# A change to a kernel

A Trainium2 kernel in Tile. Each change is traced through the code before it is run; then its result is given, and at the end why.

## The inputs

The reference program's inputs, by name, type and shape:

~~~text
x: float32 [16, 112, 512]
ctx_2048: float32 [16, 375, 512]
mask_BxS2_bf1: bool [16, 375]
L0_xattn_Wq: float32 [512, 512]
L0_xattn_Wk: float32 [512, 512]
L0_xattn_Wv: float32 [512, 512]
L0_xattn_Wo: float32 [512, 512]
L0_xattn_ln_gamma: float32 [512]
L0_xattn_ln_beta: float32 [512]
L0_xattn_gate: float32 [1]
L1_xattn_ln1_w: float32 [512]
L1_xattn_ln1_b: float32 [512]
L1_xattn_ln2_w: float32 [512]
L1_xattn_ln2_b: float32 [512]
L1_xattn_maa_x: float32 [512]
L1_xattn_maa_w1: float32 [512, 160]
L1_xattn_maa_w2: float32 [5, 32, 512]
L1_xattn_maa_stack: float32 [1, 5, 512]
L1_xattn_time_decay: float32 [512]
L1_xattn_td_w1: float32 [512, 64]
L1_xattn_td_w2: float32 [64, 512]
L1_xattn_u: float32 [32, 16, 1]
L1_xattn_Wr: float32 [512, 512]
L1_xattn_Wk: float32 [512, 512]
L1_xattn_Wv: float32 [512, 512]
L1_xattn_Wg: float32 [512, 512]
L1_xattn_Wo: float32 [512, 512]
L1_xattn_gn_w: float32 [512]
L1_xattn_gn_b: float32 [512]
L1_xattn_ffn_maa_k: float32 [512]
L1_xattn_ffn_maa_r: float32 [512]
L1_xattn_Wfk: float32 [512, 512]
L1_xattn_Wfr: float32 [512, 512]
L1_xattn_Wfv: float32 [512, 512]
~~~

## The kernel

This version passes the check below.

~~~python
from contextlib import ExitStack
import concourse.bass as bass
import concourse.tile as tile
from concourse import mybir
from concourse._compat import with_exitstack
F32 = mybir.dt.float32
U8 = mybir.dt.uint8
AF = mybir.ActivationFunctionType
ALU = mybir.AluOpType
PSUM = bass.MemoryType.PSUM
P = 128
B, T, D, S = 16, 112, 512, 375
H0, HD = 16, 32
NC = D // P
SC, NSC = 125, 3
GB = 4
NG = B // GB
N = GB * T
NS = 16
HC = P // NS
DM, DD, NF = 32, 64, 5
EPS = 1e-5
BIG = 1e30
(R_G0, R_B0, R_W1, R_B1, R_W2, R_B2, R_MX, R_MS, R_TD, R_U, R_GW, R_GB, R_FK, R_FR, R_GATE) = (
    0, 1, 2, 3, 4, 5, 6, 7, 12, 13, 14, 15, 16, 17, 18)
NR = 19
C_ID, C_MEAN, C_GMEAN, C_GSUM, C_WIN, C_SEL = 0, 128, 256, 384, 512, 760
NCONST = C_SEL + NS * P
@with_exitstack
def xattn_rwkv_kernel(ctx: ExitStack, tc: tile.TileContext, ins: dict, out: bass.AP):
    nc = tc.nc
    keep = ctx.enter_context(tc.tile_pool(name="keep", bufs=1))
    consts = keep.tile([P, NCONST], F32, name="consts")
    vecs = keep.tile([P, NR, NC], F32, name="vecs")
    st01 = keep.tile([P, 2, NC, B], F32, name="st01")
    s0 = keep.tile([P, NC, NS, B], F32, name="s0")
    eps = keep.tile([P, 1], F32, name="eps")
    tgate = keep.tile([P, 1], F32, name="tgate")
    ident = consts[:, C_ID : C_ID + P]
    mean_w = consts[:, C_MEAN : C_MEAN + P]
    gmean_w = consts[:, C_GMEAN : C_GMEAN + P]
    gsum_w = consts[:, C_GSUM : C_GSUM + P]
    def vec(row, c):
        return vecs[:, row, c : c + 1]
    nc.sync.dma_start(consts, ins["consts"])
    nc.sync.dma_start(vecs, ins["vecs"])
    nc.vector.memset(eps, EPS)
    nc.scalar.activation(tgate, vec(R_GATE, 0), AF.Tanh)
    def weights(pool, name, engine):
        w = pool.tile([P, NC, D], F32, name=name)
        engine.dma_start(w, ins[name])
        return w
    xg = []
    for g in range(NG):
        xt = keep.tile([P, NC, N], F32, name=f"x_{g}")
        xg.append(xt)
    w1 = ctx.enter_context(tc.tile_pool(name="w1", bufs=1))
    late = {}
    with ExitStack() as c0:
        w0 = c0.enter_context(tc.tile_pool(name="w0", bufs=1))
        grp = c0.enter_context(tc.tile_pool(name="grp", bufs=1))
        ctxp = c0.enter_context(tc.tile_pool(name="ctxp", bufs=2))
        kvp = c0.enter_context(tc.tile_pool(name="kvp", bufs=2))
        hp = c0.enter_context(tc.tile_pool(name="hp", bufs=3))
        sm = c0.enter_context(tc.tile_pool(name="sm", bufs=3))
        ps_mm = c0.enter_context(tc.tile_pool(name="ps_mm", bufs=2, space=PSUM))
        ps_s = c0.enter_context(tc.tile_pool(name="ps_s", bufs=2, space=PSUM))
        ps_t = c0.enter_context(tc.tile_pool(name="ps_t", bufs=2, space=PSUM))
        ps_o = c0.enter_context(tc.tile_pool(name="ps_o", bufs=2, space=PSUM))
        def load_context(b):
            raw = ctxp.tile([SC, NSC, D], F32, tag="ctx", name=f"ctx_{b}")
            nc.sync.dma_start(raw, ins["ctx"][b].rearrange("(c p) d -> p c d", p=SC))
            return raw
        wq = weights(w0, "wq", nc.sync)
        nc.sync.dma_start(xg[0], ins["x"][:, :, 0:N])
        raws = {0: load_context(0)}
        wk = weights(w0, "wk", nc.sync)
        wv = weights(w0, "wv", nc.sync)
        mrow_u8 = w0.tile([T, B * S], U8, name="mrow_u8")
        nc.gpsimd.dma_start(mrow_u8, ins["mask_row"].partition_broadcast(T))
        mcol_u8 = w0.tile([SC, B * NSC], U8, name="mcol_u8")
        nc.gpsimd.dma_start(mcol_u8, ins["mask_col"])
        mcol = w0.tile([SC, B * NSC], F32, name="mcol")
        nc.vector.tensor_copy(mcol, mcol_u8)
        wo = weights(w0, "wo", nc.gpsimd)
        nc.gpsimd.dma_start(st01, ins["st01"])
        nc.gpsimd.dma_start(s0, ins["s0"])
        def normalise(b):
            raw = raws[b]
            st = sm.tile([SC, NSC, 6], F32, tag="st", name=f"st_{b}")
            mv = sm.tile([SC, NSC, 2], F32, tag="mv", name=f"mv_{b}")
            for c in range(NSC):
                nc.vector.bn_stats(st[:, c, :], raw[:, c, :])
                nc.vector.bn_aggr(mv[:, c, :], st[:, c, :])
            rs = sm.tile([SC, NSC], F32, tag="rs", name=f"rs_{b}")
            nc.scalar.activation(rs, mv[:, :, 1], AF.Sqrt, bias=eps[:SC])
            nc.vector.reciprocal(rs, rs)
            for c in range(NSC):
                nc.vector.tensor_scalar(
                    raw[:, c, :], raw[:, c, :], mv[:, c, 0:1], rs[:, c : c + 1],
                    ALU.subtract, ALU.mult,
                )
        def keys_values(b):
            raw = raws.pop(b)
            aT = ctxp.tile([P, NC, S], F32, tag="aT", name=f"aT_{b}", bufs=1)
            for k in range(NC):
                pt = ps_mm.tile([P, 512], F32, tag="mm", name=f"pa_{b}_{k}")
                for c in range(NSC):
                    nc.tensor.transpose(
                        pt[:, c * SC : (c + 1) * SC], raw[:, c, k * P : (k + 1) * P],
                        ident[:SC, :SC],
                    )
                nc.scalar.activation(
                    aT[:, k, :], pt[:, :S], AF.Identity, bias=vec(R_B0, k), scale=vec(R_G0, k)
                )
            kT = kvp.tile([P, NC, S], F32, tag="kT", name=f"kT_{b}")
            for m in range(NC):
                pk = ps_mm.tile([P, 512], F32, tag="mm", name=f"pk_{b}_{m}")
                for k in range(NC):
                    nc.tensor.matmul(
                        pk[:, :S], wk[:, k, m * P : (m + 1) * P], aT[:, k, :],
                        start=(k == 0), stop=(k == NC - 1),
                    )
                nc.scalar.copy(kT[:, m, :], pk[:, :S])
            v = kvp.tile([SC, NSC, H0, HD + 1], F32, tag="v", name=f"v_{b}")
            for c in range(NSC):
                pv = ps_mm.tile([SC, D], F32, tag="mm", name=f"pv_{b}_{c}")
                for k in range(NC):
                    nc.tensor.matmul(
                        pv, aT[:, k, c * SC : (c + 1) * SC], wv[:, k, :],
                        start=(k == 0), stop=(k == NC - 1),
                    )
                mc = mcol[:, b * NSC + c : b * NSC + c + 1]
                nc.vector.tensor_scalar(
                    v[:, c, :, 0:HD], pv.rearrange("p (h d) -> p h d", d=HD), mc, None, ALU.mult
                )
                nc.gpsimd.tensor_copy(v[:, c, :, HD], mc.broadcast_to([SC, H0]))
            return kT, v
        def queries(g):
            qT = grp.tile([P, NC, N], F32, tag="qT", name=f"qT_{g}")
            for m in range(NC):
                pq = ps_mm.tile([P, 512], F32, tag="mm", name=f"pq_{g}_{m}")
                for k in range(NC):
                    nc.tensor.matmul(
                        pq[:, :N], wq[:, k, m * P : (m + 1) * P], xg[g][:, k, :],
                        start=(k == 0), stop=(k == NC - 1),
                    )
                nc.scalar.activation(qT[:, m, :], pq[:, :N], AF.Copy, scale=-(HD ** -0.5))
            return qT
        def attention(b, qT, kT, v, oT):
            t0 = (b % GB) * T
            mb = hp.tile([T, S], F32, tag="mb", name=f"mb_{b}", bufs=2)
            nc.gpsimd.tensor_scalar(
                mb, mrow_u8[:, b * S : (b + 1) * S], -BIG, BIG, ALU.mult, ALU.add
            )
            o = kvp.tile([T, D], F32, tag="o", name=f"o_{b}")
            prob, probT, po = {}, {}, {}
            def scores(h):
                m, r = h // 4, 32 * (h % 4)
                pss = ps_s.tile([T, 512], F32, tag="s", name=f"ps_{b}_{h}")
                nc.tensor.matmul(
                    pss[:, :S], qT[r : r + HD, m, t0 : t0 + T], kT[r : r + HD, m, :],
                    start=True, stop=True,
                )
                sc = hp.tile([T, S], F32, tag="sc", name=f"sc_{b}_{h}")
                mn = sm.tile([T, 1], F32, tag="mn", name=f"mn_{b}_{h}")
                nc.vector.tensor_tensor_reduce(
                    sc, pss[:, :S], mb, 1.0, 3.0e38, ALU.add, ALU.min, mn
                )
                pr = hp.tile([T, S], F32, tag="pr", name=f"pr_{b}_{h}")
                nc.scalar.activation(pr, sc, AF.Exp, bias=mn, scale=-1.0)
                prob[h] = pr
            def transposed(h):
                pr = prob.pop(h)
                pt = ps_t.tile([SC, NSC, T], F32, tag="t", name=f"pt_{b}_{h}")
                for c in range(NSC):
                    nc.tensor.transpose(
                        pt[:, c, :], pr[:, c * SC : (c + 1) * SC], ident[:T, :T]
                    )
                prT = hp.tile([SC, NSC, T], F32, tag="prT", name=f"prT_{b}_{h}")
                nc.vector.tensor_copy(prT, pt)
                probT[h] = prT
            def outputs(h):
                prT = probT.pop(h)
                half, hh = h // 8, h % 8
                if hh == 0:
                    po[half] = ps_o.tile([T, 8, HD + 1], F32, tag="o", name=f"po_{b}_{half}")
                for c in range(NSC):
                    nc.tensor.matmul(
                        po[half][:, hh, :], prT[:, c, :], v[:, c, h, :],
                        start=(c == 0), stop=(c == NSC - 1),
                    )
                if hh == 7:
                    rd = sm.tile([T, 8], F32, tag="rd", name=f"rd_{b}_{half}")
                    nc.vector.reciprocal(rd, po[half][:, :, HD])
                    nc.vector.tensor_tensor(
                        o[:, half * 256 : (half + 1) * 256].rearrange("p (h d) -> p h d", d=HD),
                        po[half][:, :, 0:HD],
                        rd.unsqueeze(2).broadcast_to([T, 8, HD]),
                        ALU.mult,
                    )
            for i in range(H0 + 3):
                if i < H0:
                    scores(i)
                if 0 <= i - 2 < H0:
                    transposed(i - 2)
                if 0 <= i - 3 < H0:
                    outputs(i - 3)
            pt = ps_mm.tile([P, NC, T], F32, tag="mm", name=f"pot_{b}")
            for m in range(NC):
                nc.tensor.transpose(pt[:, m, :], o[:, m * P : (m + 1) * P], ident[:T, :T])
            nc.scalar.copy(oT[:, :, t0 : t0 + T], pt)
        def project(g, oT):
            for m in range(NC):
                pp = ps_mm.tile([P, 512], F32, tag="mm", name=f"pp_{g}_{m}")
                for k in range(NC):
                    nc.tensor.matmul(
                        pp[:, :N], wo[:, k, m * P : (m + 1) * P], oT[:, k, :],
                        start=(k == 0), stop=(k == NC - 1),
                    )
                nc.vector.scalar_tensor_tensor(
                    xg[g][:, m, :], pp[:, :N], tgate, xg[g][:, m, :], ALU.mult, ALU.add
                )
        normalise(0)
        for b in range(B):
            g = b // GB
            if b % GB == 0:
                qT = queries(g)
                oT = grp.tile([P, NC, N], F32, tag="oT", name=f"oT_{g}")
                if g + 1 < NG:
                    nc.sync.dma_start(xg[g + 1], ins["x"][:, :, (g + 1) * N : (g + 2) * N])
            if b + 1 < B:
                raws[b + 1] = load_context(b + 1)
                normalise(b + 1)
            kT, v = keys_values(b)
            attention(b, qT, kT, v, oT)
            if b % GB == GB - 1:
                project(g, oT)
            if b == 1:
                maa1 = w1.tile([P, NC, NF * DM], F32, name="maa1")
                nc.gpsimd.dma_start(maa1, ins["maa1"])
                maa2a = w1.tile([4 * DM, D], F32, name="maa2a")
                nc.gpsimd.dma_start(maa2a, ins["maa2"][0 : 4 * DM, :])
                maa2b = w1.tile([DM, D], F32, name="maa2b")
                nc.gpsimd.dma_start(maa2b, ins["maa2"][4 * DM : NF * DM, :])
                td1 = w1.tile([P, NC, DD], F32, name="td1")
                nc.gpsimd.dma_start(td1, ins["td1"])
                td2 = w1.tile([DD, D], F32, name="td2")
                nc.gpsimd.dma_start(td2, ins["td2"])
                for name in ("wk1", "wv1", "wr1", "wg1"):
                    late[name] = weights(w1, name, nc.gpsimd)
    w2 = ctx.enter_context(tc.tile_pool(name="w2", bufs=1))
    act = ctx.enter_context(tc.tile_pool(name="act", bufs=1))
    tmp = ctx.enter_context(tc.tile_pool(name="tmp", bufs=3))
    rec = ctx.enter_context(tc.tile_pool(name="rec", bufs=2))
    ps_mm = ctx.enter_context(tc.tile_pool(name="ps_mm1", bufs=3, space=PSUM))
    ps_b = ctx.enter_context(tc.tile_pool(name="ps_b", bufs=2, space=PSUM))
    ps_a = ctx.enter_context(tc.tile_pool(name="ps_a", bufs=1, space=PSUM))
    for name in ("wo1", "wfk", "wfr", "wfv"):
        late[name] = weights(w2, name, nc.sync)
    gn_w = lambda c: vec(R_GW, c)
    gn_b = lambda c: vec(R_GB, c)
    def mm_tile(name):
        return ps_mm.tile([P, N], F32, tag="mm", name=name)
    def inverse_std(var, name):
        r = tmp.tile([P, N], F32, tag="rstd", name=name, bufs=1)
        nc.scalar.activation(r, var, AF.Sqrt, bias=eps)
        nc.vector.reciprocal(r, r)
        return r
    def layer_norm(src, dst, sq, rw, rb, name):
        mean = mm_tile(f"{name}_mean")
        for c in range(NC):
            nc.tensor.matmul(mean, mean_w, src[:, c, :], start=(c == 0), stop=(c == NC - 1))
        nc.vector.tensor_tensor(
            dst, src, mean.unsqueeze(1).broadcast_to([P, NC, N]), ALU.subtract
        )
        var = mm_tile(f"{name}_var")
        for c in range(NC):
            nc.scalar.activation(sq[:, c, :], dst[:, c, :], AF.Square)
            nc.tensor.matmul(var, mean_w, sq[:, c, :], start=(c == 0), stop=(c == NC - 1))
        r = inverse_std(var, f"{name}_r")
        for c in range(NC):
            nc.vector.tensor_tensor(dst[:, c, :], dst[:, c, :], r, ALU.mult)
            nc.scalar.activation(
                dst[:, c, :], dst[:, c, :], AF.Identity, bias=vec(rb, c), scale=vec(rw, c)
            )
    def token_shift(a, dst, which, g):
        a3 = a.rearrange("p c (b t) -> p (c b) t", t=T)
        d3 = dst.rearrange("p c (b t) -> p (c b) t", t=T)
        nc.vector.tensor_tensor(
            d3[:, :, 1:T], a3[:, :, 0 : T - 1], a3[:, :, 1:T], ALU.subtract
        )
        nc.vector.tensor_tensor(
            dst.rearrange("p c (b t) -> p c b t", t=T)[:, :, :, 0],
            st01[:, which, :, g * GB : (g + 1) * GB],
            a.rearrange("p c (b t) -> p c b t", t=T)[:, :, :, 0],
            ALU.subtract,
        )
    def matmul4(w, m, rhs, name):
        ps = mm_tile(name)
        for k in range(NC):
            nc.tensor.matmul(
                ps, w[:, k, m * P : (m + 1) * P], rhs[:, k, :],
                start=(k == 0), stop=(k == NC - 1),
            )
        return ps
    def recurrence(g, c, kT, wT, vT, rT):
        k_c, w_c, v_c, r_c = kT[:, c, :], wT[:, c, :], vT[:, c, :], rT[:, c, :]
        ruk = tmp.tile([P, N], F32, tag="tmp", name=f"ruk_{g}_{c}")
        nc.vector.scalar_tensor_tensor(ruk, r_c, vec(R_U, c), k_c, ALU.mult, ALU.mult)
        p_ruk = mm_tile(f"pruk_{g}_{c}")
        nc.tensor.matmul(p_ruk, gsum_w, ruk, start=True, stop=True)
        own = tmp.tile([P, N], F32, tag="tmp", name=f"own_{g}_{c}")
        nc.vector.tensor_tensor(own, p_ruk, v_c, ALU.mult)
        acc = ps_a.tile([P, N], F32, tag="acc", name=f"acc_{g}_{c}")
        k_prev = k_c.rearrange("p (b t) -> p b t", t=T)[:, :, 0 : T - 1]
        pending = []
        def summed(j, st):
            for e in range(2):
                lo = C_WIN + (NS - 1 - (j + e)) * HC
                nc.tensor.matmul(
                    acc, consts[:, lo : lo + P], st[:, e, :],
                    start=(j + e == 0), stop=(j + e == NS - 1),
                )
        for j in range(0, NS, 2):
            vb = ps_b.tile([P, 2, 512], F32, tag="vb", name=f"vb_{g}_{c}_{j}")
            kv = rec.tile([P, 2, N], F32, tag="kv", name=f"kv_{g}_{c}_{j}")
            st = rec.tile([P, 2, N], F32, tag="st", name=f"st_{g}_{c}_{j}")
            kv4 = kv.rearrange("p e (b t) -> p e b t", t=T)
            nc.scalar.copy(kv4[:, :, :, 0], s0[:, c, j : j + 2, g * GB : (g + 1) * GB])
            for e in range(2):
                at = C_SEL + (j + e) * P
                nc.tensor.matmul(
                    vb[:, e, :N], consts[:, at : at + P], v_c, start=True, stop=True
                )
                nc.vector.tensor_tensor(
                    kv4[:, e, :, 1:T],
                    vb[:, e, :N].rearrange("p (b t) -> p b t", t=T)[:, :, 0 : T - 1],
                    k_prev,
                    ALU.mult,
                )
                nc.vector.tensor_tensor_scan(
                    st[:, e, :], w_c, kv[:, e, :], 0.0, ALU.mult, ALU.add
                )
            nc.gpsimd.tensor_tensor(
                st, st, r_c.unsqueeze(1).broadcast_to([P, 2, N]), ALU.mult
            )
            pending.append((j, st))
            if len(pending) > 1:
                summed(*pending.pop(0))
        summed(*pending.pop(0))
        nc.vector.tensor_tensor(k_c, acc, own, ALU.add)
    for g in range(NG):
        x = xg[g]
        xa = act.tile([P, NC, N], F32, tag="xa", name=f"xa_{g}")
        sx = act.tile([P, NC, N], F32, tag="sx", name=f"sx_{g}")
        mix = act.tile([P, NC, N], F32, tag="mix", name=f"sq_{g}")
        layer_norm(x, xa, mix, R_W1, R_B1, f"ln1_{g}")
        token_shift(xa, sx, 1, g)
        mix = act.tile([P, NC, N], F32, tag="mix", name=f"mx_{g}")
        for c in range(NC):
            nc.vector.scalar_tensor_tensor(
                mix[:, c, :], sx[:, c, :], vec(R_MX, c), xa[:, c, :], ALU.mult, ALU.add
            )
        th_a = tmp.tile([4 * DM, N], F32, tag="th_a", name=f"tha_{g}", bufs=1)
        th_b = tmp.tile([DM, N], F32, tag="th_b", name=f"thb_{g}", bufs=1)
        for lo, th in ((0, th_a), (4 * DM, th_b)):
            rows = th.shape[0]
            ps = mm_tile(f"pth_{g}_{lo}")
            for k in range(NC):
                nc.tensor.matmul(
                    ps[:rows, :], maa1[:, k, lo : lo + rows], mix[:, k, :],
                    start=(k == 0), stop=(k == NC - 1),
                )
            nc.scalar.activation(th, ps[:rows, :], AF.Tanh)
        def mixed(f):
            xm = act.tile([P, NC, N], F32, tag="mix", name=f"xm_{g}_{f}")
            for c in range(NC):
                ps = mm_tile(f"pxm_{g}_{f}_{c}")
                cols = slice(c * P, (c + 1) * P)
                if f < 4:
                    rows = slice(f * DM, (f + 1) * DM)
                    nc.tensor.matmul(ps, maa2a[rows, cols], th_a[rows, :], start=True, stop=True)
                else:
                    nc.tensor.matmul(ps, maa2b[:, cols], th_b, start=True, stop=True)
                nc.vector.scalar_tensor_tensor(
                    xm[:, c, :], ps, vec(R_MS + f, c), sx[:, c, :], ALU.add, ALU.mult
                )
                nc.gpsimd.tensor_tensor(xm[:, c, :], xm[:, c, :], xa[:, c, :], ALU.add)
            return xm
        def state_like(tag):
            return act.tile([P, NC, N], F32, tag=tag, name=f"{tag}_{g}")
        kT, wT, vT, rT, gT = (state_like(t) for t in ("k", "w", "v", "r", "g"))
        xm = mixed(0)
        for m in range(NC):
            nc.scalar.copy(kT[:, m, :], matmul4(late["wk1"], m, xm, f"pk1_{g}_{m}"))
        xm = mixed(1)
        pd = mm_tile(f"pd_{g}")
        for k in range(NC):
            nc.tensor.matmul(
                pd[:DD, :], td1[:, k, :], xm[:, k, :], start=(k == 0), stop=(k == NC - 1)
            )
        thd = tmp.tile([DD, N], F32, tag="tmp", name=f"thd_{g}")
        nc.scalar.activation(thd, pd[:DD, :], AF.Tanh)
        w4 = wT.rearrange("p c (b t) -> p c b t", t=T)
        nc.vector.memset(w4[:, :, :, 0], 0.0)
        for m in range(NC):
            pw = mm_tile(f"pw_{g}_{m}")
            nc.tensor.matmul(pw, td2[:, m * P : (m + 1) * P], thd, start=True, stop=True)
            ew = tmp.tile([P, N], F32, tag="tmp", name=f"ew_{g}_{m}")
            nc.scalar.activation(ew, pw, AF.Exp, bias=vec(R_TD, m))
            nc.scalar.activation(
                w4[:, m, :, 1:T],
                ew.rearrange("p (b t) -> p b t", t=T)[:, :, 0 : T - 1],
                AF.Exp, scale=-1.0,
            )
        xm = mixed(2)
        for m in range(NC):
            nc.scalar.copy(vT[:, m, :], matmul4(late["wv1"], m, xm, f"pv1_{g}_{m}"))
        xm = mixed(3)
        for m in range(NC):
            nc.scalar.copy(rT[:, m, :], matmul4(late["wr1"], m, xm, f"pr1_{g}_{m}"))
        xm = mixed(4)
        for m in range(NC):
            ps = matmul4(late["wg1"], m, xm, f"pg1_{g}_{m}")
            nc.scalar.activation(gT[:, m, :], ps, AF.Sigmoid)
            nc.vector.tensor_tensor(gT[:, m, :], ps, gT[:, m, :], ALU.mult)
        for c in range(NC):
            recurrence(g, c, kT, wT, vT, rT)
        oT = kT
        for c in range(NC):
            mean = mm_tile(f"gm_{g}_{c}")
            nc.tensor.matmul(mean, gmean_w, oT[:, c, :], start=True, stop=True)
            nc.vector.tensor_tensor(oT[:, c, :], oT[:, c, :], mean, ALU.subtract)
            sq = tmp.tile([P, N], F32, tag="tmp", name=f"gsq_{g}_{c}")
            nc.scalar.activation(sq, oT[:, c, :], AF.Square)
            var = mm_tile(f"gv_{g}_{c}")
            nc.tensor.matmul(var, gmean_w, sq, start=True, stop=True)
            r = inverse_std(var, f"gr_{g}_{c}")
            nc.vector.tensor_tensor(oT[:, c, :], oT[:, c, :], r, ALU.mult)
            nc.scalar.activation(
                oT[:, c, :], oT[:, c, :], AF.Identity, bias=gn_b(c), scale=gn_w(c)
            )
            nc.gpsimd.tensor_tensor(oT[:, c, :], oT[:, c, :], gT[:, c, :], ALU.mult)
        for m in range(NC):
            ps = matmul4(late["wo1"], m, oT, f"po1_{g}_{m}")
            nc.vector.tensor_tensor(x[:, m, :], ps, x[:, m, :], ALU.add)
        xc = act.tile([P, NC, N], F32, tag="xa", name=f"xc_{g}")
        sx2 = act.tile([P, NC, N], F32, tag="sx", name=f"sx2_{g}")
        mix = act.tile([P, NC, N], F32, tag="mix", name=f"sq2_{g}")
        layer_norm(x, xc, mix, R_W2, R_B2, f"ln2_{g}")
        token_shift(xc, sx2, 0, g)
        mixes = []
        for tag, row in (("mix", R_FK), ("v", R_FR)):
            xm = act.tile([P, NC, N], F32, tag=tag, name=f"xf_{g}_{row}")
            for c in range(NC):
                nc.vector.scalar_tensor_tensor(
                    xm[:, c, :], sx2[:, c, :], vec(row, c), xc[:, c, :], ALU.mult, ALU.add
                )
            mixes.append(xm)
        kk, rr = state_like("w"), state_like("r")
        for m in range(NC):
            nc.scalar.activation(
                kk[:, m, :], matmul4(late["wfk"], m, mixes[0], f"pfk_{g}_{m}"), AF.Relu
            )
            nc.gpsimd.tensor_tensor(kk[:, m, :], kk[:, m, :], kk[:, m, :], ALU.mult)
        for m in range(NC):
            nc.scalar.activation(
                rr[:, m, :], matmul4(late["wfr"], m, mixes[1], f"pfr_{g}_{m}"), AF.Sigmoid
            )
        for m in range(NC):
            ps = matmul4(late["wfv"], m, kk, f"pfv_{g}_{m}")
            nc.vector.tensor_tensor(rr[:, m, :], ps, rr[:, m, :], ALU.mult)
            nc.vector.tensor_tensor(x[:, m, :], x[:, m, :], rr[:, m, :], ALU.add)
            nc.sync.dma_start(out[:, m, g * N : (g + 1) * N], x[:, m, :])
def _constants():
    import numpy as np
    c = np.zeros((P, NCONST), np.float32)
    i = np.arange(P)
    by_i, by_j = i // NS, i % HC
    c[:, C_ID : C_ID + P] = np.eye(P, dtype=np.float32)
    c[:, C_MEAN : C_MEAN + P] = 1.0 / D
    c[:, C_GMEAN : C_GMEAN + P] = (by_j[:, None] == by_j[None, :]) / NS
    c[:, C_GSUM : C_GSUM + P] = by_i[:, None] == by_j[None, :]
    c[i, C_WIN + (NS - 1) * HC + by_i] = 1.0
    for j in range(NS):
        sel = (by_j[:, None] == by_i[None, :]) & (i[:, None] // HC == j)
        c[:, C_SEL + j * P : C_SEL + (j + 1) * P] = sel
    return c
def _layout(inp):
    import numpy as np
    a = {k: np.asarray(v) for k, v in inp.items()}
    L0, L1 = "L0_xattn_", "L1_xattn_"
    def chunks(m):
        return m.reshape(NC, P, -1).transpose(1, 0, 2)
    perm = np.arange(D).reshape(NC, HC, NS).transpose(0, 2, 1).reshape(-1)
    ctx, mask = a["ctx_2048"], a["mask_BxS2_bf1"].view(np.uint8)
    rows = [a[L0 + "ln_gamma"], a[L0 + "ln_beta"], a[L1 + "ln1_w"], a[L1 + "ln1_b"],
            a[L1 + "ln2_w"], a[L1 + "ln2_b"], a[L1 + "maa_x"], *a[L1 + "maa_stack"][0],
            a[L1 + "time_decay"], a[L1 + "u"].reshape(-1), a[L1 + "gn_w"][perm], a[L1 + "gn_b"][perm],
            a[L1 + "ffn_maa_k"], a[L1 + "ffn_maa_r"], np.repeat(a[L0 + "gate"], D)]
    d = {
        "consts": _constants(),
        "vecs": np.stack(rows).reshape(NR, NC, P).transpose(2, 0, 1),
        "x": chunks(a["x"].reshape(B * T, D).T),
        "ctx": ctx,
        "mask_row": mask.reshape(-1),
        "mask_col": mask.reshape(B, NSC, SC).transpose(2, 0, 1).reshape(SC, B * NSC),
        "st01": ctx[:, 0:2].reshape(B, 2, NC, P).transpose(3, 1, 2, 0),
        "s0": ctx[:, 2 : 2 + NS].reshape(B, NC, P, NS).transpose(2, 1, 3, 0),
        "maa1": chunks(a[L1 + "maa_w1"]),
        "maa2": a[L1 + "maa_w2"].reshape(NF * DM, D),
        "td1": chunks(a[L1 + "td_w1"]),
        "td2": a[L1 + "td_w2"],
    }
    for name, src in (("wq", L0 + "Wq"), ("wk", L0 + "Wk"), ("wv", L0 + "Wv"), ("wo", L0 + "Wo"),
                      ("wk1", L1 + "Wk"), ("wv1", L1 + "Wv"), ("wr1", L1 + "Wr"),
                      ("wg1", L1 + "Wg"), ("wo1", L1 + "Wo"), ("wfk", L1 + "Wfk"),
                      ("wfr", L1 + "Wfr"), ("wfv", L1 + "Wfv")):
        w = a[src].T
        if name in ("wv1", "wg1"):
            w = w[:, perm]
        elif name == "wo1":
            w = w[perm]
        d[name] = chunks(w)
    return {k: np.ascontiguousarray(v) for k, v in d.items()}
def kernel(**inputs):
    import numpy as np
    import concourse.bacc as bacc
    from concourse.bass_utils import run_bass_kernel_spmd
    nc = bacc.Bacc("TRN2", target_bir_lowering=False, num_devices=1)
    arrays, ins = {}, {}
    for name, a in _layout(inputs).items():
        arrays[f"in_{name}"] = a
        ins[name] = nc.dram_tensor(
            f"in_{name}", a.shape, mybir.dt.from_np(a.dtype), kind="ExternalInput"
        ).ap()
    out = nc.dram_tensor("out_0", (P, NC, B * T), F32, kind="ExternalOutput").ap()
    with tile.TileContext(nc) as tc:
        xattn_rwkv_kernel(tc, ins, out)
    r = run_bass_kernel_spmd(nc, [arrays], core_ids=[0])
    got = r.results[0]["out_0"]
    return np.ascontiguousarray(got.transpose(2, 1, 0).reshape(B, T, D))
~~~

## The check

Each version is built for the chip and then run in the instruction-level simulator with its race detector on. The run must end, and the outputs must be finite and agree with the reference within bounds. A version can fail by a data race, a semaphore race, a deadlock, NaN or inf, wrong values, a read of memory that it has not written, or a refusal by the build. The simulator fills memory that was never written with NaN and refuses most reads of bytes that still belong to an earlier tile. Tile gives a tile its slot at its first write; tiles of one tag take their slots in the order in which the code first writes them, while other ready work may be reordered; a deadlock over slots is found when the kernel is built.

## Change 1, to the kernel above

~~~diff
--- before.py
+++ after.py
@@ -20,12 +20,13 @@
 HC = P // NS
 DM, DD, NF = 32, 64, 5
 EPS = 1e-5
-BIG = 1e30
+BIG = 3e38
 (R_G0, R_B0, R_W1, R_B1, R_W2, R_B2, R_MX, R_MS, R_TD, R_U, R_GW, R_GB, R_FK, R_FR, R_GATE) = (
     0, 1, 2, 3, 4, 5, 6, 7, 12, 13, 14, 15, 16, 17, 18)
 NR = 19
 C_ID, C_MEAN, C_GMEAN, C_GSUM, C_WIN, C_SEL = 0, 128, 256, 384, 512, 760
-NCONST = C_SEL + NS * P
+C_HEAD = C_SEL + NS * P
+NCONST = C_HEAD + NC * P
 @with_exitstack
 def xattn_rwkv_kernel(ctx: ExitStack, tc: tile.TileContext, ins: dict, out: bass.AP):
     nc = tc.nc
@@ -61,12 +62,11 @@
         grp = c0.enter_context(tc.tile_pool(name="grp", bufs=1))
         ctxp = c0.enter_context(tc.tile_pool(name="ctxp", bufs=2))
         kvp = c0.enter_context(tc.tile_pool(name="kvp", bufs=2))
-        hp = c0.enter_context(tc.tile_pool(name="hp", bufs=3))
+        hp = c0.enter_context(tc.tile_pool(name="hp", bufs=4))
         sm = c0.enter_context(tc.tile_pool(name="sm", bufs=3))
         ps_mm = c0.enter_context(tc.tile_pool(name="ps_mm", bufs=2, space=PSUM))
-        ps_s = c0.enter_context(tc.tile_pool(name="ps_s", bufs=2, space=PSUM))
+        ps_s = c0.enter_context(tc.tile_pool(name="ps_s", bufs=4, space=PSUM))
         ps_t = c0.enter_context(tc.tile_pool(name="ps_t", bufs=2, space=PSUM))
-        ps_o = c0.enter_context(tc.tile_pool(name="ps_o", bufs=2, space=PSUM))
         def load_context(b):
             raw = ctxp.tile([SC, NSC, D], F32, tag="ctx", name=f"ctx_{b}")
             nc.sync.dma_start(raw, ins["ctx"][b].rearrange("(c p) d -> p c d", p=SC))
@@ -78,13 +78,23 @@
         wv = weights(w0, "wv", nc.sync)
         mrow_u8 = w0.tile([T, B * S], U8, name="mrow_u8")
         nc.gpsimd.dma_start(mrow_u8, ins["mask_row"].partition_broadcast(T))
-        mcol_u8 = w0.tile([SC, B * NSC], U8, name="mcol_u8")
-        nc.gpsimd.dma_start(mcol_u8, ins["mask_col"])
-        mcol = w0.tile([SC, B * NSC], F32, name="mcol")
-        nc.vector.tensor_copy(mcol, mcol_u8)
         wo = weights(w0, "wo", nc.gpsimd)
         nc.gpsimd.dma_start(st01, ins["st01"])
         nc.gpsimd.dma_start(s0, ins["s0"])
+        def load_recurrent():
+            maa1 = w1.tile([P, NC, NF * DM], F32, name="maa1")
+            nc.gpsimd.dma_start(maa1, ins["maa1"])
+            maa2a = w1.tile([4 * DM, D], F32, name="maa2a")
+            nc.gpsimd.dma_start(maa2a, ins["maa2"][0 : 4 * DM, :])
+            maa2b = w1.tile([DM, D], F32, name="maa2b")
+            nc.gpsimd.dma_start(maa2b, ins["maa2"][4 * DM : NF * DM, :])
+            td1 = w1.tile([P, NC, DD], F32, name="td1")
+            nc.gpsimd.dma_start(td1, ins["td1"])
+            td2 = w1.tile([DD, D], F32, name="td2")
+            nc.gpsimd.dma_start(td2, ins["td2"])
+            late.update(maa1=maa1, maa2a=maa2a, maa2b=maa2b, td1=td1, td2=td2)
+            for name in ("wk1", "wv1", "wr1", "wg1"):
+                late[name] = weights(w1, name, nc.gpsimd)
         def normalise(b):
             raw = raws[b]
             st = sm.tile([SC, NSC, 6], F32, tag="st", name=f"st_{b}")
@@ -100,10 +110,11 @@
                     raw[:, c, :], raw[:, c, :], mv[:, c, 0:1], rs[:, c : c + 1],
                     ALU.subtract, ALU.mult,
                 )
-        def keys_values(b):
+        kTs, vs, qTs, oTs = {}, {}, {}, {}
+        def context_units(b):
             raw = raws.pop(b)
             aT = ctxp.tile([P, NC, S], F32, tag="aT", name=f"aT_{b}", bufs=1)
-            for k in range(NC):
+            def turn(k):
                 pt = ps_mm.tile([P, 512], F32, tag="mm", name=f"pa_{b}_{k}")
                 for c in range(NSC):
                     nc.tensor.transpose(
@@ -113,8 +124,9 @@
                 nc.scalar.activation(
                     aT[:, k, :], pt[:, :S], AF.Identity, bias=vec(R_B0, k), scale=vec(R_G0, k)
                 )
-            kT = kvp.tile([P, NC, S], F32, tag="kT", name=f"kT_{b}")
-            for m in range(NC):
+            kTs[b] = kT = kvp.tile([P, NC, S], F32, tag="kT", name=f"kT_{b}")
+            vs[b] = v = kvp.tile([SC, NSC, D], F32, tag="v", name=f"v_{b}")
+            def key(m):
                 pk = ps_mm.tile([P, 512], F32, tag="mm", name=f"pk_{b}_{m}")
                 for k in range(NC):
                     nc.tensor.matmul(
@@ -122,23 +134,25 @@
                         start=(k == 0), stop=(k == NC - 1),
                     )
                 nc.scalar.copy(kT[:, m, :], pk[:, :S])
-            v = kvp.tile([SC, NSC, H0, HD + 1], F32, tag="v", name=f"v_{b}")
-            for c in range(NSC):
+            def value(c):
                 pv = ps_mm.tile([SC, D], F32, tag="mm", name=f"pv_{b}_{c}")
                 for k in range(NC):
                     nc.tensor.matmul(
                         pv, aT[:, k, c * SC : (c + 1) * SC], wv[:, k, :],
                         start=(k == 0), stop=(k == NC - 1),
                     )
-                mc = mcol[:, b * NSC + c : b * NSC + c + 1]
-                nc.vector.tensor_scalar(
-                    v[:, c, :, 0:HD], pv.rearrange("p (h d) -> p h d", d=HD), mc, None, ALU.mult
-                )
-                nc.gpsimd.tensor_copy(v[:, c, :, HD], mc.broadcast_to([SC, H0]))
-            return kT, v
-        def queries(g):
-            qT = grp.tile([P, NC, N], F32, tag="qT", name=f"qT_{g}")
-            for m in range(NC):
+                nc.scalar.copy(v[:, c, :], pv)
+            def turn2(k):
+                turn(k)
+                turn(k + 1)
+            return (
+                [lambda k=k: turn2(k) for k in (0, 2)]
+                + [lambda m=m: key(m) for m in range(NC)]
+                + [lambda c=c: value(c) for c in range(NSC)]
+            )
+        def query_units(g):
+            qTs[g] = qT = grp.tile([P, NC, N], F32, tag="qT", name=f"qT_{g}", bufs=2)
+            def query(m):
                 pq = ps_mm.tile([P, 512], F32, tag="mm", name=f"pq_{g}_{m}")
                 for k in range(NC):
                     nc.tensor.matmul(
@@ -146,72 +160,10 @@
                         start=(k == 0), stop=(k == NC - 1),
                     )
                 nc.scalar.activation(qT[:, m, :], pq[:, :N], AF.Copy, scale=-(HD ** -0.5))
-            return qT
-        def attention(b, qT, kT, v, oT):
-            t0 = (b % GB) * T
-            mb = hp.tile([T, S], F32, tag="mb", name=f"mb_{b}", bufs=2)
-            nc.gpsimd.tensor_scalar(
-                mb, mrow_u8[:, b * S : (b + 1) * S], -BIG, BIG, ALU.mult, ALU.add
-            )
-            o = kvp.tile([T, D], F32, tag="o", name=f"o_{b}")
-            prob, probT, po = {}, {}, {}
-            def scores(h):
-                m, r = h // 4, 32 * (h % 4)
-                pss = ps_s.tile([T, 512], F32, tag="s", name=f"ps_{b}_{h}")
-                nc.tensor.matmul(
-                    pss[:, :S], qT[r : r + HD, m, t0 : t0 + T], kT[r : r + HD, m, :],
-                    start=True, stop=True,
-                )
-                sc = hp.tile([T, S], F32, tag="sc", name=f"sc_{b}_{h}")
-                mn = sm.tile([T, 1], F32, tag="mn", name=f"mn_{b}_{h}")
-                nc.vector.tensor_tensor_reduce(
-                    sc, pss[:, :S], mb, 1.0, 3.0e38, ALU.add, ALU.min, mn
-                )
-                pr = hp.tile([T, S], F32, tag="pr", name=f"pr_{b}_{h}")
-                nc.scalar.activation(pr, sc, AF.Exp, bias=mn, scale=-1.0)
-                prob[h] = pr
-            def transposed(h):
-                pr = prob.pop(h)
-                pt = ps_t.tile([SC, NSC, T], F32, tag="t", name=f"pt_{b}_{h}")
-                for c in range(NSC):
-                    nc.tensor.transpose(
-                        pt[:, c, :], pr[:, c * SC : (c + 1) * SC], ident[:T, :T]
-                    )
-                prT = hp.tile([SC, NSC, T], F32, tag="prT", name=f"prT_{b}_{h}")
-                nc.vector.tensor_copy(prT, pt)
-                probT[h] = prT
-            def outputs(h):
-                prT = probT.pop(h)
-                half, hh = h // 8, h % 8
-                if hh == 0:
-                    po[half] = ps_o.tile([T, 8, HD + 1], F32, tag="o", name=f"po_{b}_{half}")
-                for c in range(NSC):
-                    nc.tensor.matmul(
-                        po[half][:, hh, :], prT[:, c, :], v[:, c, h, :],
-                        start=(c == 0), stop=(c == NSC - 1),
-                    )
-                if hh == 7:
-                    rd = sm.tile([T, 8], F32, tag="rd", name=f"rd_{b}_{half}")
-                    nc.vector.reciprocal(rd, po[half][:, :, HD])
-                    nc.vector.tensor_tensor(
-                        o[:, half * 256 : (half + 1) * 256].rearrange("p (h d) -> p h d", d=HD),
-                        po[half][:, :, 0:HD],
-                        rd.unsqueeze(2).broadcast_to([T, 8, HD]),
-                        ALU.mult,
-                    )
-            for i in range(H0 + 3):
-                if i < H0:
-                    scores(i)
-                if 0 <= i - 2 < H0:
-                    transposed(i - 2)
-                if 0 <= i - 3 < H0:
-                    outputs(i - 3)
-            pt = ps_mm.tile([P, NC, T], F32, tag="mm", name=f"pot_{b}")
-            for m in range(NC):
-                nc.tensor.transpose(pt[:, m, :], o[:, m * P : (m + 1) * P], ident[:T, :T])
-            nc.scalar.copy(oT[:, :, t0 : t0 + T], pt)
-        def project(g, oT):
-            for m in range(NC):
+            return [lambda m=m: query(m) for m in range(NC)]
+        def project_units(g):
+            oT = oTs.pop(g)
+            def project(m):
                 pp = ps_mm.tile([P, 512], F32, tag="mm", name=f"pp_{g}_{m}")
                 for k in range(NC):
                     nc.tensor.matmul(
@@ -221,34 +173,126 @@
                 nc.vector.scalar_tensor_tensor(
                     xg[g][:, m, :], pp[:, :N], tgate, xg[g][:, m, :], ALU.mult, ALU.add
                 )
+            return [lambda m=m: project(m) for m in range(NC)]
+        masks, dens = {}, {}
+        def scores(b, m):
+            if m == 0:
+                masks[b] = mb = hp.tile([T, S], F32, tag="mb", name=f"mb_{b}", bufs=2)
+                nc.gpsimd.tensor_scalar(
+                    mb, mrow_u8[:, b * S : (b + 1) * S], -BIG, BIG, ALU.mult, ALU.add
+                )
+                nc.gpsimd.tensor_scalar(mb, mb, 10.0, 1.0, ALU.mult, ALU.mult)
+                dens[b] = sm.tile([T, H0], F32, tag="den", name=f"den_{b}", bufs=2)
+            qT, kT, mb, t0 = qTs[b // GB], kTs[b], masks[b], (b % GB) * T
+            pss = []
+            for hh in range(4):
+                r = HD * hh
+                ps = ps_s.tile([T, 512], F32, tag="s", name=f"ps_{b}_{m}_{hh}")
+                nc.tensor.matmul(
+                    ps[:, :S], qT[r : r + HD, m, t0 : t0 + T], kT[r : r + HD, m, :],
+                    start=True, stop=True,
+                )
+                pss.append(ps)
+            prs = []
+            for hh in range(4):
+                h = 4 * m + hh
+                sc = hp.tile([T, S], F32, tag="sc", name=f"sc_{b}_{h}")
+                mn = sm.tile([T, 1], F32, tag="mn", name=f"mn_{b}_{h}", bufs=6)
+                nc.vector.tensor_tensor_reduce(
+                    sc, pss[hh][:, :S], mb, 1.0, 3.0e38, ALU.add, ALU.min, mn
+                )
+                pr = hp.tile([T, S], F32, tag="pr", name=f"pr_{b}_{h}", bufs=8)
+                nc.scalar.activation(
+                    pr, sc, AF.Exp, bias=mn, scale=-1.0, accum_out=dens[b][:, h : h + 1]
+                )
+                prs.append(pr)
+            return prs
+        def transposed(b, m, c, prs):
+            pt = ps_t.tile([SC, 4, T], F32, tag="t", name=f"pt_{b}_{m}_{c}")
+            for hh in range(4):
+                nc.tensor.transpose(
+                    pt[:, hh, :], prs[hh][:, c * SC : (c + 1) * SC], ident[:T, :T]
+                )
+            prT = hp.tile([SC, 4, T], F32, tag="prT", name=f"prT_{b}_{m}_{c}")
+            nc.vector.tensor_copy(prT, pt)
+            return prT
+        def outputs(b, m, prTs, oR):
+            po = ps_mm.tile([P, T], F32, tag="mm", name=f"po_{b}_{m}")
+            v = vs[b]
+            for c in range(NSC):
+                for hh in range(4):
+                    lo = (4 * m + hh) * HD
+                    nc.tensor.matmul(
+                        po[hh * HD : (hh + 1) * HD, :], v[:, c, lo : lo + HD], prTs[c][:, hh, :],
+                        start=(c == 0), stop=(c == NSC - 1),
+                    )
+            nc.scalar.copy(oR[:, m, :], po)
+        def divide(b, oR):
+            rden = sm.tile([T, H0], F32, tag="rden", name=f"rden_{b}", bufs=2)
+            nc.vector.reciprocal(rden, dens.pop(b))
+            pd = ps_mm.tile([P, NC, T], F32, tag="mm", name=f"pden_{b}")
+            nc.tensor.transpose(pd[:H0, 0, :], rden, ident[:T, :T])
+            rdT = sm.tile([H0, T], F32, tag="rdT", name=f"rdT_{b}", bufs=2)
+            nc.vector.tensor_copy(rdT, pd[:H0, 0, :])
+            pb = ps_mm.tile([P, NC, T], F32, tag="mm", name=f"pbc_{b}")
+            for m in range(NC):
+                nc.tensor.matmul(
+                    pb[:, m, :], consts[:H0, C_HEAD + m * P : C_HEAD + (m + 1) * P], rdT,
+                    start=True, stop=True,
+                )
+            t0 = (b % GB) * T
+            nc.vector.tensor_tensor(oTs[b // GB][:, :, t0 : t0 + T], pb, oR, ALU.mult)
         normalise(0)
-        for b in range(B):
-            g = b // GB
-            if b % GB == 0:
-                qT = queries(g)
-                oT = grp.tile([P, NC, N], F32, tag="oT", name=f"oT_{g}")
-                if g + 1 < NG:
-                    nc.sync.dma_start(xg[g + 1], ins["x"][:, :, (g + 1) * N : (g + 2) * N])
-            if b + 1 < B:
-                raws[b + 1] = load_context(b + 1)
-                normalise(b + 1)
-            kT, v = keys_values(b)
-            attention(b, qT, kT, v, oT)
-            if b % GB == GB - 1:
-                project(g, oT)
-            if b == 1:
-                maa1 = w1.tile([P, NC, NF * DM], F32, name="maa1")
-                nc.gpsimd.dma_start(maa1, ins["maa1"])
-                maa2a = w1.tile([4 * DM, D], F32, name="maa2a")
-                nc.gpsimd.dma_start(maa2a, ins["maa2"][0 : 4 * DM, :])
-                maa2b = w1.tile([DM, D], F32, name="maa2b")
-                nc.gpsimd.dma_start(maa2b, ins["maa2"][4 * DM : NF * DM, :])
-                td1 = w1.tile([P, NC, DD], F32, name="td1")
-                nc.gpsimd.dma_start(td1, ins["td1"])
-                td2 = w1.tile([DD, D], F32, name="td2")
-                nc.gpsimd.dma_start(td2, ins["td2"])
-                for name in ("wk1", "wv1", "wr1", "wg1"):
-                    late[name] = weights(w1, name, nc.gpsimd)
+        for unit in query_units(0) + context_units(0):
+            unit()
+        units, before, oR = [], None, None
+        for i in range(NC * B + 1):
+            b, m = divmod(i, NC)
+            if i < NC * B:
+                if m == 0:
+                    g = b // GB
+                    if b % GB == 0:
+                        oTs[g] = grp.tile([P, NC, N], F32, tag="oT", name=f"oT_{g}", bufs=2)
+                        if g + 1 < NG:
+                            nc.sync.dma_start(xg[g + 1], ins["x"][:, :, (g + 1) * N : (g + 2) * N])
+                    if b + 1 < B:
+                        raws[b + 1] = load_context(b + 1)
+                        normalise(b + 1)
+                        units += context_units(b + 1)
+                        if (b + 1) % GB == 0:
+                            units += query_units(g + 1)
+                    if b == 1:
+                        load_recurrent()
+                prs = scores(b, m)
+            todo = -(-len(units) // (NC - m)) if i < NC * B else len(units)
+            mine, units = units[:todo], units[todo:]
+            mine = mine + [None] * (3 - len(mine))
+            if mine[0]:
+                mine[0]()
+            if before:
+                bb, bm, bprs = before
+                if bm == 0:
+                    oR = kvp.tile([P, NC, T], F32, tag="oR", name=f"oR_{bb}")
+                prTs = [transposed(bb, bm, 0, bprs), transposed(bb, bm, 1, bprs)]
+                if mine[1]:
+                    mine[1]()
+                prTs.append(transposed(bb, bm, 2, bprs))
+                if mine[2]:
+                    mine[2]()
+                outputs(bb, bm, prTs, oR)
+                for unit in mine[3:]:
+                    unit()
+                if bm == NC - 1:
+                    divide(bb, oR)
+                    if bb % GB == GB - 1:
+                        units += project_units(bb // GB)
+            else:
+                for unit in mine[1:]:
+                    if unit:
+                        unit()
+            before = (b, m, prs) if i < NC * B else None
+        for unit in units:
+            unit()
     w2 = ctx.enter_context(tc.tile_pool(name="w2", bufs=1))
     act = ctx.enter_context(tc.tile_pool(name="act", bufs=1))
     tmp = ctx.enter_context(tc.tile_pool(name="tmp", bufs=3))
@@ -369,7 +413,7 @@
             ps = mm_tile(f"pth_{g}_{lo}")
             for k in range(NC):
                 nc.tensor.matmul(
-                    ps[:rows, :], maa1[:, k, lo : lo + rows], mix[:, k, :],
+                    ps[:rows, :], late["maa1"][:, k, lo : lo + rows], mix[:, k, :],
                     start=(k == 0), stop=(k == NC - 1),
                 )
             nc.scalar.activation(th, ps[:rows, :], AF.Tanh)
@@ -380,9 +424,9 @@
                 cols = slice(c * P, (c + 1) * P)
                 if f < 4:
                     rows = slice(f * DM, (f + 1) * DM)
-                    nc.tensor.matmul(ps, maa2a[rows, cols], th_a[rows, :], start=True, stop=True)
+                    nc.tensor.matmul(ps, late["maa2a"][rows, cols], th_a[rows, :], start=True, stop=True)
                 else:
-                    nc.tensor.matmul(ps, maa2b[:, cols], th_b, start=True, stop=True)
+                    nc.tensor.matmul(ps, late["maa2b"][:, cols], th_b, start=True, stop=True)
                 nc.vector.scalar_tensor_tensor(
                     xm[:, c, :], ps, vec(R_MS + f, c), sx[:, c, :], ALU.add, ALU.mult
                 )
@@ -398,7 +442,7 @@
         pd = mm_tile(f"pd_{g}")
         for k in range(NC):
             nc.tensor.matmul(
-                pd[:DD, :], td1[:, k, :], xm[:, k, :], start=(k == 0), stop=(k == NC - 1)
+                pd[:DD, :], late["td1"][:, k, :], xm[:, k, :], start=(k == 0), stop=(k == NC - 1)
             )
         thd = tmp.tile([DD, N], F32, tag="tmp", name=f"thd_{g}")
         nc.scalar.activation(thd, pd[:DD, :], AF.Tanh)
@@ -406,7 +450,7 @@
         nc.vector.memset(w4[:, :, :, 0], 0.0)
         for m in range(NC):
             pw = mm_tile(f"pw_{g}_{m}")
-            nc.tensor.matmul(pw, td2[:, m * P : (m + 1) * P], thd, start=True, stop=True)
+            nc.tensor.matmul(pw, late["td2"][:, m * P : (m + 1) * P], thd, start=True, stop=True)
             ew = tmp.tile([P, N], F32, tag="tmp", name=f"ew_{g}_{m}")
             nc.scalar.activation(ew, pw, AF.Exp, bias=vec(R_TD, m))
             nc.scalar.activation(
@@ -486,6 +530,8 @@
     for j in range(NS):
         sel = (by_j[:, None] == by_i[None, :]) & (i[:, None] // HC == j)
         c[:, C_SEL + j * P : C_SEL + (j + 1) * P] = sel
+    for h in range(H0):
+        c[h, C_HEAD + h * HD : C_HEAD + (h + 1) * HD] = 1.0
     return c
 def _layout(inp):
     import numpy as np
@@ -505,7 +551,6 @@
         "x": chunks(a["x"].reshape(B * T, D).T),
         "ctx": ctx,
         "mask_row": mask.reshape(-1),
-        "mask_col": mask.reshape(B, NSC, SC).transpose(2, 0, 1).reshape(SC, B * NSC),
         "st01": ctx[:, 0:2].reshape(B, 2, NC, P).transpose(3, 1, 2, 0),
         "s0": ctx[:, 2 : 2 + NS].reshape(B, NC, P, NS).transpose(2, 1, 3, 0),
         "maa1": chunks(a[L1 + "maa_w1"]),
~~~

### Trace

1. The diff, hunk by hunk.
   - `BIG` goes from 1e30 to 3e38. `NCONST` grows by `NC * P` = 512 columns (`C_HEAD`).
   - `hp` goes from 3 to 4 bufs, `ps_s` from 2 to 4, and `ps_o` is removed.
   - The `mcol` tiles are removed. The late loads move to `load_recurrent`.
   - `keys_values` becomes `context_units`: `v` is now [125, 3, 512] and is no longer masked.
   - `queries` becomes `query_units`, with tag `qT` at `bufs=2`.
   - `project` becomes a list of units.
   - `scores`, `transposed` and `outputs` now work on four heads. `pr` has 8 bufs, `mn` 6, `prT` is [125, 4, 112], and `den` comes from `accum_out`. `divide` is new.
   - The driver loop has 65 trips. `oT` has 2 bufs and `oR` replaces `o`.
   - Later reads use `late[...]`. The host constants gain the head rows.

2. PSUM. `ps_mm` takes 2 banks, `ps_s` 4 and `ps_t` 2, which is 8 of 8. The largest tiles, `[P, 512]` and `[SC, D]`, stay within 2048 bytes; `pt` of [125, 4, 112] is 1792 bytes. PSUM fits.

3. Do the four interleaved groups in `po` destroy each other? The outputs are `po[hh * HD : (hh + 1) * HD, :]`, at partitions 0, 32, 64 and 96. The Trainium skill's PSUM page states that `first_mm` clears bits per bank and per 32-partition quadrant, so the groups are independent. They are column tiles, which that page allows in one bank on disjoint partitions. The row-tiled `scores` matmuls write four separate tiles, hence four banks. No fault here.

4. Driver order. Before the loop, 4 query units and 9 context units run.
   - Trip 0: `units` has 9 entries, `todo` = ceil(9/4) = 3, leaving 6. Trip 1 takes 2, trip 2 takes 2, and trip 3 takes the last 2, so `kTs[1]` and `vs[1]` are written before trip 4.
   - Trip 12 (b = 3) has 13 units, query units included; `xg[1]` was loaded at trip 0. They are taken as 4, 3, 3, 3.
   - Trip 16: `divide(3, oR)` runs, then `project_units(0)` appends four units, all taken by trip 19.
   - Trip 64: `todo` = 0, `outputs(15, 3)` and `divide(15)` run, and `project_units(3)` is drained by the final loop.

   Every read follows its write in the code.

5. Slot order. `pr` holds 4 tiles from the previous trip and 4 from the present one, which is 8 of 8. `v_{b+2}` is first written after trip 4(b+1), because the 3 units of that trip are two `turn2` and one `key`; `outputs(b, 3)` reads `v_b` in that trip. `aT` has one slot, and the readers of its earlier tile all stand earlier in the code. No cycle over slots is visible.

6. Mask values. For a masked element, 0 * -3e38 + 3e38 = 3e38, and the second `tensor_scalar(mb, mb, 10.0, 1.0, ...)` gives 3e39, above the fp32 maximum of about 3.4e38. So `mb` becomes +inf there. In `scores`, `sc` is inf, `mn` is the finite minimum where any key is allowed, and `Exp` of -inf is 0 by the skill's ScalarE page. The numbers come out right, but an inf exists on the way at run time. This matters only if the kernel is built.

7. SBUF during the first phase, in bytes per partition. All pools below are open together: `keep` and `w1` enclose `c0`, and the `w1` tiles are written at `b == 1` and live on.
   - `keep`: consts 3320*4 = 13280; vecs 304; st01 512; s0 4096; x 4*7168 = 28672; eps and tgate 64 padded. Sum 46928.
   - `w1`: maa1 2560, maa2a 2048, maa2b 2048, td1 1024, td2 2048, four weights 32768. Sum 42496.
   - `w0`: four weights 32768, mrow_u8 6000. Sum 38768.
   - `grp`: qT 2*7168, oT 2*7168. Sum 28672.
   - `ctxp`: ctx 2*6144, aT 6000. Sum 18288.
   - `kvp`: kT 2*6000, v 2*6144, oR 2*1792. Sum 27872.
   - `hp`: sc 4*1500, pr 8*1500, mb 2*1500, prT 4*1792. Sum 28168.
   - `sm`: st, mv, rs, mn, den, rden and two 448-byte rdT. About 1800.

   Total: 46928 + 42496 + 38768 + 28672 + 18288 + 27872 + 28168 + 1800 = 232992.

8. Against the limit. The skill's SBUF page gives 224 KiB active, 229376 bytes, and about 208 KiB usable, 212992, after the descriptor scratch. The total exceeds the usable space by about 20000 bytes and even the whole active partition by about 3600.

9. Does the same sum hold for the passing kernel? There, `keep` is 44880, `w1` 42496, `w0` about 39008, `grp` 14336, `ctxp` 18288, `kvp` 12000 + 12672 + 4096 = 28768, `hp` 4500 + 4500 + 3000 + 4032 = 16032, and `sm` about 1200. The total is about 205000, which fits in 212992. The growth is therefore mostly 14336 in `grp`, 12136 in `hp` and 2048 in `consts`. The method agrees with the kernel known to build.

10. Could a slot be shared so that the sum shrinks? `wq`, `wk`, `wv` and `wo` are all used across the batches, and the four `x_g` persist. The two `qT`, two `oT` and eight `pr` slots belong to separate tags with explicit counts. `w0` closes only after `for unit in units: unit()`. Nothing printed frees space before the attention pools need it.

11. Remaining places. The head constants fill 16*32 = 512 columns and `divide` reads rows `:H0`, all written on the host. `pb` is PSUM and `oR` is SBUF, which is legal for VectorE. `accum_out` writes each `den` column before `divide` reads it. The second phase needs about 204600 bytes: keep 46928, w1 42496, w2 32768, act 57344, tmp 10752, rec 14336. It fits.

12. Weighing. The shortage of SBUF is met at the build, on every schedule, before any value exists. The inf in `mb` would come only at run time. The forecast is a refusal by the build for lack of SBUF space in the attention phase.

Verdict before the run: the build refuses it (chance of passing: 5 in 100).

### Result

The version was refused by the build.

~~~text
ValueError: Not enough space for pool "hp" with 27.5625 kb per partition, max_allocated=0 in MemoryType.SB. There was 9.5 kb per partition left
  Pool allocated at kernel.py:65
  line 585, in kernel: xattn_rwkv_kernel(tc, ins, out)
~~~

## Trying a fix

Steps 7 and 8 found this: hp asks 27.5625 kb where 9.5 kb is left, and sm's 1824 bytes follow, so 20320 bytes are missing. Three 8192-byte recurrent weights, unread in this phase, can move to w2. Step 6's overflow to inf is mended too.

~~~diff
--- before.py
+++ after.py
@@ -94,5 +94,5 @@
             nc.gpsimd.dma_start(td2, ins["td2"])
             late.update(maa1=maa1, maa2a=maa2a, maa2b=maa2b, td1=td1, td2=td2)
-            for name in ("wk1", "wv1", "wr1", "wg1"):
+            for name in ("wk1",):
                 late[name] = weights(w1, name, nc.gpsimd)
         def normalise(b):
@@ -182,5 +182,4 @@
                     mb, mrow_u8[:, b * S : (b + 1) * S], -BIG, BIG, ALU.mult, ALU.add
                 )
-                nc.gpsimd.tensor_scalar(mb, mb, 10.0, 1.0, ALU.mult, ALU.mult)
                 dens[b] = sm.tile([T, H0], F32, tag="den", name=f"den_{b}", bufs=2)
             qT, kT, mb, t0 = qTs[b // GB], kTs[b], masks[b], (b % GB) * T
@@ -301,5 +300,5 @@
     ps_b = ctx.enter_context(tc.tile_pool(name="ps_b", bufs=2, space=PSUM))
     ps_a = ctx.enter_context(tc.tile_pool(name="ps_a", bufs=1, space=PSUM))
-    for name in ("wo1", "wfk", "wfr", "wfv"):
+    for name in ("wv1", "wr1", "wg1", "wo1", "wfk", "wfr", "wfv"):
         late[name] = weights(w2, name, nc.sync)
     gn_w = lambda c: vec(R_GW, c)
~~~

The move frees 24576 bytes against 20320 missing, so hp and sm fit with 4256 to spare. The later phase keeps its total of about 204640 bytes, and all attention slot counts stand. Masked entries stay at a finite 3e38, whose exponential is still 0. The remaining risk is a fault in the new attention code that the refusal hid, such as the accumulator output or the interleaved groups. Chance of passing: 85 in 100.

The patched version passed the check.

The run confirms that the attention pools now fit and that the values agree; it was not made on a chip. The patch cures the fault for the check. It gives up loading `wv1`, `wr1` and `wg1` during attention. One slot for `oT` with only two weights moved would also free enough. Whether the inf alone would have failed was never run.

## Why change 1 failed

SBUF pools open together share one partition, near 208 KiB of usable space by the Trainium skill's SBUF page, and `w1` stays open through attention, although its weights are read only afterwards. The base kernel fitted with one slot each for `qT` and `oT` and the smaller `hp`.

On a chip. The build refuses this version, so no program exists and nothing reaches a chip.

The trace in hindsight. The forecast was right. Steps 7 and 8 decided it: the sum of 232992 against 212992 is sound, though mostly unrounded and without saying which pool would be refused. Step 9 is false in "`sm` about 1200": the base kernel's `sm` is 672 rounded to 32 bytes, so its total is about 204600 and still fits. Step 5 is false for trips 12, 28 and 44 in "the 3 units of that trip": 13 units give four there, two `turn2` and two `key`; `v` still comes later. Step 6's overflow of 3e38 times 10 to inf follows from the code, but the refusal left it not run. The patched version lacks it: `BIG` is still 3e38, and `nc.gpsimd.tensor_scalar(mb, mb, 10.0, 1.0, ...)` is gone.

To carry over. When a change adds slots to tiles of several KiB or widens pools, add up in bytes every pool open at that moment, including enclosing pools that hold weights preloaded for a later phase, and compare the sum with the roughly 208 KiB usable per partition.
